# A change to a kernel

A Trainium2 kernel in Tile. Each change is traced through the code before it is run; then its result is given, and at the end why.

## The inputs

From the reference program:

~~~python
kernel_name = 'mk_gnn_resnorm_d1_gnn_r8_98109c'
_drawn_inputs = setup_inputs
def setup_inputs(seed: int=0):
    np.random.seed(seed)
    _w = jnp.asarray
    def _rec_inputs():
        import jax
        import jax.numpy as jnp
        _gk = jax.random.key(seed)
        x = -8.776e-05 + 1 * jax.random.normal(jax.random.fold_in(_gk, 1), (12500, 128), jnp.float32)
        src = jax.random.randint(jax.random.fold_in(_gk, 2), (400000,), 0, 12500, jnp.int32)
        dst = jnp.minimum((12500 * jax.random.uniform(jax.random.fold_in(_gk, 3), (400000,)) ** 2.0).astype(jnp.int32), 99999)
        _o = jnp.argsort(dst, stable=True)
        src = src[_o]
        dst = dst[_o]
        edge_weight = jax.random.uniform(jax.random.fold_in(_gk, 12), (400000,), jnp.float32, 0.0, 12)
        return (x, src, dst, edge_weight)
    x, src, dst, edge_weight = _rec_inputs()
    def _L0_gnn_setup():
        import jax, jax.numpy as jnp
        import numpy as np
        import math
        N_ATOMS = 5000
        HIDDEN = 128
        NUM_RBF = 50
        CUTOFF = 10.0
        N_EDGES = 80000
        key = jax.random.key(seed)
        ks = jax.random.split(key, 12)
        s = lambda fan_in: 1.0 / np.sqrt(fan_in)
        inp = {'h': jax.random.normal(ks[0], (N_ATOMS, HIDDEN), dtype=jnp.float32), 'edge_index': jax.random.randint(ks[1], (2, N_EDGES), 0, N_ATOMS, dtype=jnp.int64), 'distances': jax.random.uniform(ks[2], (N_EDGES,), dtype=jnp.float32) * 12.0, 'fw1': jax.random.uniform(ks[3], (NUM_RBF, HIDDEN), jnp.float32, -s(NUM_RBF), s(NUM_RBF)), 'fb1': jnp.zeros((HIDDEN,), jnp.float32), 'fw2': jax.random.uniform(ks[4], (HIDDEN, HIDDEN), jnp.float32, -s(HIDDEN), s(HIDDEN)), 'fb2': jnp.zeros((HIDDEN,), jnp.float32), 'pw': jax.random.uniform(ks[5], (HIDDEN, HIDDEN), jnp.float32, -s(HIDDEN), s(HIDDEN)), 'pb': jnp.zeros((HIDDEN,), jnp.float32), 'mw1': jax.random.uniform(ks[6], (HIDDEN, HIDDEN), jnp.float32, -s(HIDDEN), s(HIDDEN)), 'mb1': jnp.zeros((HIDDEN,), jnp.float32), 'mw2': jax.random.uniform(ks[7], (HIDDEN, HIDDEN), jnp.float32, -s(HIDDEN), s(HIDDEN)), 'mb2': jnp.zeros((HIDDEN,), jnp.float32)}
        return inp
    _L0_gnn_all = _L0_gnn_setup()
    _L0_gnn_in = {k: v for k, v in _L0_gnn_all.items() if k in ('fw1', 'fb1', 'fw2', 'fb2', 'pw', 'pb', 'mw1', 'mb1', 'mw2', 'mb2')}
    del _L0_gnn_all
    return {'x': x, 'src': src, 'dst': dst, 'edge_weight': edge_weight, 'L0_gnn_fw1': _L0_gnn_in['fw1'], 'L0_gnn_fb1': _L0_gnn_in['fb1'], 'L0_gnn_fw2': _L0_gnn_in['fw2'], 'L0_gnn_fb2': _L0_gnn_in['fb2'], 'L0_gnn_pw': _L0_gnn_in['pw'], 'L0_gnn_pb': _L0_gnn_in['pb'], 'L0_gnn_mw1': _L0_gnn_in['mw1'], 'L0_gnn_mb1': _L0_gnn_in['mb1'], 'L0_gnn_mw2': _L0_gnn_in['mw2'], 'L0_gnn_mb2': _L0_gnn_in['mb2']}
def setup_inputs(seed=0):
    import zlib
    import numpy as np
    out = dict(_drawn_inputs(seed))
    spreads = {'L0_gnn_fb1': (0.0, 0.8),
     'L0_gnn_fb2': (0.0, 0.346),
     'L0_gnn_pb': (0.0, 0.432),
     'L0_gnn_mb1': (0.0, 0.512),
     'L0_gnn_mb2': (0.0, 0.1)}
    factors = {'edge_weight': 4.688, 'L0_gnn_fw1': 8.0, 'L0_gnn_fw2': 7.36, 'L0_gnn_pw': 3.245}
    for name, (base, spread) in spreads.items():
        noise = np.random.default_rng([zlib.crc32(name.encode()), seed]).standard_normal(out[name].shape)
        drawn = base * np.exp(spread * noise) if base else spread * noise
        out[name] = jnp.asarray(drawn.astype(out[name].dtype))
    for name, factor in factors.items():
        out[name] = (out[name] * factor).astype(out[name].dtype)
    return out
~~~

## The kernel

This version passes the check below. Parts that the changes do not touch are left out, as marked.

~~~python
import math
from contextlib import ExitStack
import concourse.bass as bass
import concourse.tile as tile
from concourse import mybir
from concourse.bass import ds
from concourse.masks import make_identity
from concourse._compat import with_exitstack
F32 = mybir.dt.float32
BF16 = mybir.dt.bfloat16
I32 = mybir.dt.int32
AF = mybir.ActivationFunctionType
OP = mybir.AluOpType
AX = mybir.AxisListType
PSUM = bass.MemoryType.PSUM
DRAM = bass.MemoryType.DRAM
P = 128
CUTOFF = 10.0
NUM_RBF = 50
KR = NUM_RBF + 1
LN_EPS = 1e-5
W = 128
QT = 4
QE = QT * P
WS = 500
SB = 14
RB = 8
ROWS = (180, 435, 500, 512, 512, 512, 474)
CAPS = (58, 124, 136, 136, 136, 136, 132)
QB = (0, 7, 26, 48, 70, 93, 115, 141)
NC_ = len(QB) - 1
WIDE_C = 4
NQ = QB[-1]
AHEAD = 3
AHEAD_X = 4
FROM_X = 8
GOT = 8
LATER = 40, 4
CLEARED = 3000
CLEAR_Q = 28
CLEAR_C = 2
PACK_US = 1.5
DONE = (0.162, 5)
NODES = 70
@with_exitstack
def kernel_body(
# ... lines 47 to 59 left out
    mb1: bass.AP,
    mw2: bass.AP,
    mb2: bass.AP,
    out: bass.AP,
):
    nc = tc.nc
    N, H = x.shape
    E = src.shape[0]
    R_MAX = max(ROWS)
    NT = -(-N // P)
    NP = 2 * NQ
    MW = 2 * (NQ * QE + QE)
    CLEAR = (0, 128 * P, 384 * P, MW)
    assert H == P == W and GOT == LATER[1] + 4 and E == P * sum(ROWS) and E % P == 0 and W <= N <= 1 << SB
    assert R_MAX < 1 << (32 - RB - SB) and MW % P == 0 and len(CAPS) == len(ROWS) == NC_
    assert all(cap <= r for cap, r in zip(CAPS, ROWS))
    width = CUTOFF / NUM_RBF * 0.5
    keep = ctx.enter_context(tc.tile_pool(name="keep", bufs=1))
    dram = ctx.enter_context(tc.tile_pool(name="dram", bufs=1, space=DRAM))
    work = ctx.enter_context(tc.tile_pool(name="work", bufs=2))
    ps = ctx.enter_context(tc.tile_pool(name="ps", bufs=2, space=PSUM))
    x_sb = {}
    def load_x(t0, name="x4", bufs=8):
        t = work.tile([P, 4, H], F32, name=name, bufs=bufs)
        node_dma(t0, t, x, False)
        x_sb[t0] = t
    def rows(t0, n=4):
        return [min(P, N - t * P) for t in range(t0, min(t0 + n, NT))]
    def alike(r):
        full = sum(1 for m in r if m == P)
        return [v for v in ((0, full, P), (full, len(r) - full, r[-1])) if v[1]]
    def node_dma(t0, sb, dr, store):
        for a, m, k in alike(rows(t0)):
            d = dr[(t0 + a) * P:(t0 + a) * P + m * k].rearrange("(t p) f -> p t f", p=k)
            s = sb[:k, a:a + m]
            nc.sync.dma_start(d, s) if store else nc.sync.dma_start(s, d)
    raw = {}
    def load_rows(c):
        raw[c] = []
        for name, ap, dt in (("r_d", edge_weight, I32), ("r_dst", dst, I32), ("r_src", src, I32)):
            t = work.tile([P, R_MAX], dt, name=name, bufs=2)[:, :ROWS[c]]
            v = ap[P * sum(ROWS[:c]):P * sum(ROWS[:c + 1])].rearrange("(r l) -> r l", r=P)
            nc.sync.dma_start(t, v if ap is not edge_weight else v.bitcast(I32))
            raw[c].append(t)
    order = ctx.enter_context(tc.manual_schedule())
    ident = keep.tile([P, P], F32, name="ident")
    make_identity(nc, ident)
    iota_i = keep.tile([P, WS], I32, name="iota_i")
    nc.gpsimd.iota(iota_i, pattern=[[1, WS]], base=0, channel_multiplier=0)
    part_i = keep.tile([P, 1], I32, name="part_i")
    nc.gpsimd.iota(part_i, pattern=[[0, 1]], base=0, channel_multiplier=1)
    zero_i = keep.tile([P, 376], I32, name="zero_i")
    nc.gpsimd.memset(zero_i, 0)
    packed = dram.tile([3, MW], I32, name="packed")
    def clear_packed(k, eng):
        a, b = CLEAR[k:k + 2]
        for i in range(3):
            v = packed[i, a:b].rearrange("(p w) -> p w", p=P)
            for w0 in range(0, (b - a) // P, 376):
                n = min(376, (b - a) // P - w0)
                eng.dma_start(v[:, w0:w0 + n], zero_i[:, :n])
    clear_packed(0, nc.gpsimd)
    aggT = keep.tile([P, N], F32, name="aggT")
    to_clear = [(n0, min(n0 + WS, N)) for n0 in range(0, N, WS)]
    def clear(pieces=1, to=N):
        while pieces and to_clear and to_clear[0][0] < to:
            a, b = to_clear.pop(0)
            nc.scalar.activation(aggT[:, a:b], iota_n[:, :b - a], AF.Copy, scale=0.0)
            pieces -= 1
    def row(ap):
        return ap.rearrange("(o f) -> o f", o=1)
    def load(name, shape, ap, eng=nc.sync):
        t = keep.tile(shape, F32, name=name)
        eng.dma_start(t, ap)
        return t
    def load_bias(name, ap, eng=nc.sync):
        return load(name + "_f", [96, H], row(ap).to_broadcast([96, H]), eng)
# ... lines 137 to 139 left out
    for t0 in range(0, 4 * AHEAD_X, 4):
        load_x(t0)
    w1_sb = keep.tile([P, H], F32, name="w1_sb")
    fb2_f, mb1_f, mb2_f = (keep.tile([96, H], F32, name=k) for k in ("fb2_f", "mb1_f", "mb2_f"))
    fw2_sb, mw1_sb, mw2_sb = (keep.tile([H, H], F32, name=k)
# ... lines 145 to 150 left out
    half_pi = keep.tile([P, 1], F32, name="half_pi")
    nc.vector.memset(half_pi, math.pi / 2)
    warm = keep.tile([P, 1], F32, name="warm")
    nc.scalar.copy(warm, half_pi)
    ones = keep.tile([P, P], F32, name="ones")
    nc.vector.memset(ones, 1.0)
    ones_b = keep.tile([96, QE], BF16, name="ones_b")
    nc.vector.memset(ones_b, 1.0)
    bias_b = {}
    for name in ("pb", "fb2", "mb1", "mb2"):
        bias_b[name] = keep.tile([96, 4, H], BF16, name=name + "_b")
        nc.vector.memset(bias_b[name], 0.0)
    took = keep.tile([P, NC_], F32, name="took")
    nc.vector.memset(took, 0.0)
    low = keep.tile([P, NC_], F32, name="low")
    nc.vector.memset(low, 0.0)
    iota_n = keep.tile([P, WS], F32, name="iota_n")
    nc.vector.tensor_copy(iota_n, iota_i)
    part_f = keep.tile([P, 1], F32, name="part_f")
    nc.vector.tensor_copy(part_f, part_i)
    even = keep.tile([64, 64], F32, name="even")
    nc.vector.tensor_copy(even.rearrange("p (m t) -> p m t", t=2),
                          ident[:64, 0:64:2][:, :, None].to_broadcast([64, 32, 2]))
    before = keep.tile([P, P], F32, name="before")
    nc.vector.tensor_scalar(before, iota_n[:, :P], part_f, None, op0=OP.is_gt)
    third, side, end = (keep.tile([P, 1], F32, name=k) for k in ("third", "side", "end"))
    def sides():
        nc.vector.tensor_scalar(third, part_f, -1.0, 1.0 / 3, op0=OP.add, op1=OP.mult)
        for v in (1.5, -1.5):
            nc.vector.tensor_scalar(third, third, v * (1 << 23), None, op0=OP.add)
        nc.vector.scalar_tensor_tensor(side, third, -3.0, part_f, op0=OP.mult, op1=OP.add)
        nc.vector.tensor_scalar(side, side, float(MW), None, op0=OP.mult)
        nc.vector.tensor_scalar(end, part_f, 2.0, float(2 * NQ * QE), op0=OP.mult, op1=OP.add)
    k_f, rbf_scale, rbf_bias = (keep.tile([P, 1], F32, name=k)
                                for k in ("k_f", "rbf_scale", "rbf_bias"))
    def centers():
        nc.vector.tensor_scalar(k_f, part_f, 64.0, -64.0, op0=OP.is_ge, op1=OP.mult)
        nc.vector.tensor_add(k_f, k_f, part_f)
        nc.vector.tensor_scalar(rbf_scale, k_f, float(NUM_RBF), None, op0=OP.is_lt)
        nc.vector.tensor_scalar(rbf_bias, k_f, -CUTOFF / (NUM_RBF - 1), rbf_scale,
                                op0=OP.mult, op1=OP.mult)
    def part_of(name, t, k, less=True):
        p = keep.tile([96, H], BF16, name=f"{name}_p{k}")
        nc.scalar.copy(p, t)
        nc.scalar.copy(bias_b[name][32 * k:32 * k + 1],
                       p[32 * k:32 * k + 1, None, :].to_broadcast([1, 4, H]))
        if k < 2 and less:
            nc.vector.tensor_sub(t, t, p)
        return lambda: nc.vector.tensor_sub(t, t, p)
    def rows_times(to, lT, w, bias_b, r):
        for a, c, m in alike(r):
            nc.tensor.matmul(to[:m, a:a + c, :], ones_b[:, :m], bias_b[:, :c, :], start=True,
                             stop=False)
            for k in range(a, a + c):
                nc.tensor.matmul(to[:m, k, :], lT[:, k * P:k * P + m], w, start=False,
                                 stop=(k == a + c - 1))
    srci = keep.tile([P, NP, 2], I32, name="srci")
    cut = keep.tile([P, NP, 2], F32, name="cut")
    dl = keep.tile([P, NP, 2], F32, name="dl")
    base_i = keep.tile([1, NP], I32, name="base_i")
    cnt = keep.tile([P, NC_], F32, name="cnt")
    span = keep.tile([P, NC_], F32, name="span")
    run = keep.tile([P, 1], F32, name="run")
    bad_i = keep.tile([1, 1], I32, name="bad_i")
    late_f = keep.tile([P, NC_], F32, name="late_f")
    nc.vector.memset(late_f, 0.0)
    lim = keep.tile([64, NC_], F32, name="lim")
    def limits():
        for c in range(NC_):
            nc.vector.tensor_scalar(lim[:, c:c + 1], part_f[:64], float(2 * QB[c] - DONE[1]), 0.0,
                                    op0=OP.add, op1=OP.max)
        nc.vector.scalar_tensor_tensor(lim, lim, DONE[0], lim, op0=OP.mult, op1=OP.mult)
    def done_to(p):
        return int(DONE[0] * max(p - DONE[1], 0) ** 2) - 1
    proj = dram.tile([N, H], F32, name="proj")
    near_d = dram.tile([NP, 2 * P], F32, name="near_d")
    def bank():
        return ps.tile([P, 512], F32, name="bank", bufs=4)
    def twice_silu(ph, s, t):
        nc.scalar.activation(t, ph, AF.Tanh, scale=0.5)
        nc.vector.scalar_tensor_tensor(s, t, 1.0, ph, op0=OP.add, op1=OP.mult)
    def fold(to, d, tmp, tmp_i):
        nc.vector.tensor_scalar(tmp_i, d, 1.0 / (2 * CUTOFF), None, op0=OP.mult)
        nc.vector.scalar_tensor_tensor(to, tmp_i, -2 * CUTOFF, d, op0=OP.mult, op1=OP.add)
        nc.vector.scalar_tensor_tensor(to, to, -1.0, to, op0=OP.mult, op1=OP.max)
        nc.vector.tensor_scalar(tmp, to, -1.0, 2 * CUTOFF, op0=OP.mult, op1=OP.add)
        nc.vector.tensor_tensor(to, to, tmp, OP.min)
    def cosine(to):
        nc.scalar.activation(to, to, AF.Sin, bias=half_pi[:to.shape[0]], scale=-math.pi / CUTOFF)
    LB = RB + SB
    def one(n):
        return 0.14 + 0.00112 * n
    def two_a_cycle(n):
        return 0.13 + 0.0006 * n
    clock = [4.2]
    pool = [0.0]
    there_at = {}
    summed = {}
    awake = [0.0] * NC_
    known = [0]
    fetched = [0]
    most = [FROM_X]
    times = [0]
    def fetches(until, most):
        while fetched[0] < min(most, known[0]) and pool[0] <= until:
            q = fetched[0]
            fetch(q, table=x if q < FROM_X else None)
            pool[0] = max(pool[0], summed.get(q - (GOT if q < sum(LATER) else LATER[1]), 0.0)) + 5.15
            there_at[q] = pool[0] + 2.2
            fetched[0] += 1
    def pack(c):
        if 1 < c < NC_ - 1:
            load_rows(c + 1)
        R, CAP = ROWS[c], CAPS[c]
        bits = (R - 1).bit_length()
        def rowed(dt, name, n=R, bufs=1):
            return work.tile([P, max(n, R_MAX) if n == R else max(CAPS)], dt, name=name,
                             bufs=bufs)[:, :n]
        r_d, r_dst, r_src = raw[c]
        dma = nc.gpsimd if c == 0 else nc.sync
        first = work.tile([P, 1], F32, name="first")
        nc.vector.tensor_copy(first, r_dst[:, 0:1])
# ... lines 273 to 278 left out
        nc.vector.tensor_scalar(cnt[:, c:c + 1], gone[:, R - 1:R], -1.0, float(R),
                                op0=OP.mult, op1=OP.add)
        step = rowed(I32, "step")
        nc.vector.scalar_tensor_tensor(step, drop, 0.0, gone, op0=OP.is_equal, op1=OP.mult)
        yield one(R) + 0.1
        at = bank()
        nc.tensor.matmul(at[:, 0:1], before, cnt[:, c:c + 1], start=True, stop=(c == 0))
        if c:
            nc.tensor.matmul(at[:, 0:1], ones, run, start=False, stop=True)
            nc.vector.tensor_add(run, run, cnt[:, c:c + 1])
        else:
            nc.vector.tensor_copy(run, cnt[:, 0:1])
        rel = rowed(I32, "rel")
# ... lines 292 to 295 left out
        yield two_a_cycle(R)
        nc.vector.tensor_reduce(span[:, c:c + 1], relc, AX.X, OP.max, apply_absolute_value=True)
        yield one(R)
        nodes = rowed(I32, "nodes", bufs=2)
        nc.vector.scalar_tensor_tensor(nodes, rel, SB, r_src, op0=OP.logical_shift_left,
                                       op1=OP.bitwise_or)
        yield one(R)
        nc.vector.scalar_tensor_tensor(nodes, step, LB, nodes, op0=OP.logical_shift_left,
                                       op1=OP.bitwise_or)
        yield one(R)
        for b in range(bits):
            if b == 2:
                at_f = work.tile([P, 1], F32, name="at_f")
                nc.vector.tensor_scalar(at_f, at[:, 0:1], 2.0, end, op0=OP.mult, op1=OP.min)
                at_i = work.tile([P, 1], I32, name="at_i")
                nc.vector.tensor_add(at_i, at_f, side)
                yield 0.4
            k = 1 << b
            n = min(R - k, CAP + sum(1 << j for j in range(b + 1, bits)))
            go = rowed(I32, "go")
            nc.vector.tensor_scalar(go[:, :n + k], nodes[:, :n + k], 31 - LB - b, 31,
# ... lines 317 to 319 left out
            if b < bits - 1:
# ... lines 321 to 326 left out
                nodes = after
            else:
                nc.vector.copy_predicated(nodes[:, :n], m, nodes[:, k:n + k])
            yield one(n)
            nc.vector.copy_predicated(r_d[:, :n], m, r_d[:, k:n + k])
            yield one(n)
        front = nodes[:, :CAP]
        to = rowed(I32, "to", CAP)
        nc.vector.tensor_scalar(to, front, SB, (1 << RB) - 1, op0=OP.logical_shift_right,
                                op1=OP.bitwise_and)
        nc.vector.tensor_scalar(to, to, first, None, op0=OP.add)
# ... lines 338 to 346 left out
        line = work.tile([P, max(CAPS), 2], I32, name="line", bufs=2)[:, :CAP]
# ... lines 348 to 357 left out
        awake[c] = pool[0] + (3.5 if c == 0 else 4.0)
# ... lines 359 to 365 left out
        p0, np_ = 2 * QB[c], 2 * (QB[c + 1] - QB[c])
        pair = work.tile([64, 3, 512], I32, name="pair", bufs=1)
        dma.dma_start(pair[:np_], packed[:, p0 * 512:(p0 + np_) * 512]
                          .rearrange("s (p w) -> p s w", w=512))
        awake[c] = max(awake[c], clock[0]) + 3.5
        yield 0
        def paired(dt, name):
            return work.tile([64, 256], dt, name=name, bufs=1)[:np_]
        length = paired(I32, "length")
        nc.vector.tensor_tensor(pair[:np_, 0], pair[:np_, 0], pair[:np_, 1], OP.bitwise_or)
        nc.vector.tensor_tensor(length, pair[:np_, 0, 1::2], pair[:np_, 2, 1::2], OP.bitwise_or)
        dma.dma_start(near_d[p0:p0 + np_], length.bitcast(F32))
        stored.add(c)
        two = paired(I32, "two")
        nc.vector.tensor_tensor(two, pair[:np_, 0, ::2], pair[:np_, 2, ::2], OP.bitwise_or)
        part = paired(I32, "part")
        nc.vector.tensor_scalar(part, two, SB, (1 << SB) - 1, op0=OP.logical_shift_right,
                                op1=OP.bitwise_and)
        f_src = paired(F32, "f_src")
        if c == NC_ - 1:
            spread = paired(F32, "f_cut")
            nc.vector.scalar_tensor_tensor(spread, two, float(1 << 2 * SB), iota_n[:np_, :256],
                                           op0=OP.is_lt, op1=OP.mult)
            nc.vector.tensor_add(f_src, part, spread)
            nc.vector.tensor_scalar(f_src, f_src, float(N - 1), None, op0=OP.min)
        else:
            nc.vector.tensor_scalar(f_src, part, float(N - 1), None, op0=OP.min)
        yield 2.2
        tp = bank().rearrange("p (f j e) -> p f j e", f=4, j=2)
        def later():
            if c > 1:
                awake[c] = clock[0] + 3.0
            return 0.0 if c > 1 else 0.5
        def to_places(k, f, to):
            for j in range(2):
                nc.tensor.transpose(tp[:, k, j, :np_], f[:, j * P:(j + 1) * P], ident[:np_, :np_])
            yield later()
            nc.vector.tensor_copy(to[:, p0:p0 + np_, :].rearrange("p r j -> p j r"),
                                  tp[:, k, :, :np_])
        yield from to_places(0, f_src, srci)
        clock[0] += 1.2
        if c == 0:
            pool[0] = clock[0] + 0.4
            awake[0] = math.inf
        known[0] = QB[c + 1]
        yield 0
        part = paired(I32, "part")
        nc.vector.tensor_scalar(part, two, (1 << SB) - 1, None, op0=OP.bitwise_and)
        base = work.tile([64, 1], F32, name="base")[:np_]
        nc.vector.tensor_scalar(base, part[:, 0:1], float((CLEARED if c <= CLEAR_C else N) - W),
                                None, op0=OP.min)
        yield 0.6
        if c < WIDE_C:
            nc.tensor.matmul(tp[:np_, 3, 1, 0:1], even[:np_, :np_], base, start=True, stop=True)
            yield later()
            base = work.tile([64, 1], F32, name="base")[:np_]
            nc.vector.tensor_copy(base, tp[:np_, 3, 1, 0:1])
            yield 0.7
        f_dl = paired(F32, "f_dl")
        nc.vector.tensor_scalar(f_dl, part, base, None, op0=OP.subtract)
        yield from to_places(1, f_dl, dl)
        nc.tensor.matmul(tp[0:1, 3, 0, :np_], base, ident[:np_, :np_], start=True, stop=True)
        yield later()
        nc.vector.tensor_copy(base_i[:, p0:p0 + np_], tp[0:1, 3, 0, :np_])
        yield 2.2
        mark = paired(F32, "mark")
        nc.vector.tensor_scalar(mark, two, float(1 << 2 * SB), -1.0, op0=OP.is_ge, op1=OP.mult)
        nc.vector.scalar_tensor_tensor(late_f[:np_, c:c + 1], base, lim[:np_, c:c + 1],
                                       mark[:, 0:1], op0=OP.is_lt, op1=OP.mult)
        f_cut = paired(F32, "f_cut")
        nc.vector.tensor_scalar(f_cut, length.bitcast(F32), -2 * CUTOFF, 2 * CUTOFF,
                                op0=OP.max, op1=OP.min)
        nc.scalar.activation(f_cut, f_cut, AF.Sin, scale=math.pi / (2 * CUTOFF))
        nc.scalar.activation(f_cut, f_cut, AF.Square)
        nc.vector.tensor_reduce(low[:np_, c:c + 1], length.bitcast(F32), AX.X, OP.min)
        yield 1.0
        inside = paired(F32, "inside")
        nc.vector.scalar_tensor_tensor(inside, f_dl, 0.0, mark, op0=OP.is_ge, op1=OP.mult)
        yield 0.42
        nc.vector.scalar_tensor_tensor(inside, f_dl, float(W), inside, op0=OP.is_lt, op1=OP.mult,
                                       accum_out=took[:np_, c:c + 1])
        yield 0.42
        nc.vector.scalar_tensor_tensor(f_cut, f_cut, -1.0, mark, op0=OP.add, op1=OP.mult)
        yield from to_places(2, f_cut, cut)
        yield 1.3
    xT_of = {}
    def turn(t0, x4=None):
        r = [P] * 4 if x4 is not None else rows(t0)
        n = sum(r)
        xp = bank()
        if x4 is None:
            x4 = x_sb.pop(t0)
        for k, m in enumerate(r):
            nc.tensor.transpose(xp[:, k * P:k * P + m], x4[:m, k, :], ident[:m, :m])
        xT = work.tile([P, 4 * P], F32, name="xT", bufs=3)
        nc.scalar.copy(xT[:, :n], xp[:, :n])
        xT_of[t0] = xT
    def project(t0):
        r = rows(t0)
        h = bank().rearrange("p (k f) -> p k f", k=4)
        rows_times(h, xT_of.pop(t0), pw_sb, bias_b["pb"], r)
        hp = work.tile([P, 4, H], F32, name="hp", bufs=3)
        for a, c, m in alike(r):
            nc.scalar.copy(hp[:m, a:a + c], h[:m, a:a + c])
        node_dma(t0, hp, proj, True)
    def multiply(q):
        turn("got", got_of[q])
        h = bank().rearrange("p (k f) -> p k f", k=4)
        rows_times(h, xT_of.pop("got"), pw_sb, bias_b["pb"], [P] * 4)
        nc.scalar.copy(got_of[q], h)
    d_of, rbf_of, ph_of, t_of, s_of, pu_of, got_of, pa_of, hot_of = ({} for _ in range(9))
    quad_sb = [keep.tile([P, QT, H], F32, name=f"quad{k}") for k in range(GOT)]
    def own(q, name, also):
        k = q % (4 if q >= LATER[0] + GOT else 2)
        if k > 1:
            return quad_sb[LATER[1] + 2 * also + k - 2]
        if (name, k) not in own_sb:
            own_sb[name, k] = keep.tile([P, QT, H], F32, name=f"{name}{k}")
        return own_sb[name, k]
    own_sb = {}
    def fetch(q, idx=None, table=None):
        q_at = q if q >= 0 else NQ
        got = quad_sb[q % (GOT if q_at < LATER[0] else LATER[1])]
        for j in range(QT):
            i = srci[:, 2 * q + j // 2, j % 2:j % 2 + 1] if idx is None else idx[:, j:j + 1]
            nc.gpsimd.indirect_dma_start(
                out=got[:, j, :], out_offset=None, in_=proj if table is None else table,
                in_offset=bass.IndirectOffsetOnAxis(ap=i, axis=0))
        got_of[q] = got
    def quads(o):
        return [q for q in (2 * o, 2 * o + 1) if q < NQ]
    def radial(o, lengths, eng=None):
        d = work.tile([P, QE], F32, name="d", bufs=3)
        for h, ap in enumerate(lengths):
            (eng or nc.sync).dma_start(d[h * 64:h * 64 + 64], ap.to_broadcast([64, QE]))
        d_of[o] = d, len(lengths)
    next_o = [0]
    def radials(to):
        while next_o[0] < min(to, -(-NQ // 2)):
            o = next_o[0]
            if not all(chunk_of(q) in stored for q in quads(o)):
                break
            radial(o, [near_d[2 * q:2 * q + 2].rearrange("(o p) e -> o (p e)", o=1)
                       for q in quads(o)])
            next_o[0] += 1
    def chunk_of(q):
        return max(c for c in range(NC_) if QB[c] <= q)
    def basis(o):
        d, n = d_of.pop(o)
        u = n * 64
        rbf = work.tile([P, QE], F32, name="rbf")
        nc.scalar.activation(rbf[:u], d[:u], AF.Square, bias=rbf_bias[:u], scale=rbf_scale[:u])
        nc.scalar.activation(rbf[:u], rbf[:u], AF.Exp, scale=-1.0 / (2.0 * width * width))
        rbf_of[o] = rbf, n
    def first(o):
        rbf, n = rbf_of.pop(o)
        ph = ps.tile([P, 2, QE], F32, name="ph", bufs=1)
        for h in range(n):
            p0 = h * 64
            nc.tensor.matmul(ph[:, h, :], w1_sb[p0:p0 + KR], rbf[p0:p0 + KR], start=True, stop=True)
        ph_of[o] = ph, n
    def tanh(o):
        ph, n = ph_of[o]
        t = work.tile([P, 2, QE], F32, name="t", bufs=1)
        nc.scalar.activation(t[:, :n], ph[:, :n], AF.Tanh, scale=0.5)
        t_of[o] = t
    def silu(o):
        ph, n = ph_of.pop(o)
        s = work.tile([P, 2, QE], F32, name="s")
        nc.vector.scalar_tensor_tensor(s[:, :n], t_of.pop(o)[:, :n], 1.0, ph[:, :n],
                                       op0=OP.add, op1=OP.mult)
        for h in range(n):
            s_of[2 * o + h] = s[:, h]
    def second(q):
        s = s_of.pop(q)
        pu = bank()
        nc.tensor.matmul(pu, ones_b[:, :P], bias_b["fb2"].rearrange("k j f -> k (j f)"), start=True,
                         stop=False)
        for j in range(QT):
            nc.tensor.matmul(pu[:, j * H:(j + 1) * H], s[:, j * P:(j + 1) * P], fw2_h,
                             start=False, stop=(j == QT - 1))
        pu_of[q] = pu
    def message(q):
        msg = own(q, "msg", 0)
        nc.vector.tensor_mul(msg, pu_of.pop(q).rearrange("p (j f) -> p j f", j=QT), got_of.pop(q))
        return msg
    def place(q):
        hot = own(q, "hot", 1)
        for j in range(QT):
            at = 2 * q + j // 2, slice(j % 2, j % 2 + 1)
            nc.vector.tensor_scalar(hot[:, j, :], iota_n[:, :W], dl[:, at[0], at[1]],
                                    cut[:, at[0], at[1]], op0=OP.is_equal, op1=OP.mult)
        hot_of[q] = hot
    def windows(q):
        return 1 if chunk_of(q) < WIDE_C else 2
    def sum_up(q, msg):
        hot = hot_of.pop(q)
        if q % 2 == 0:
            pa_of["two"] = ps.tile([P, 2, 2 * W], F32, name="sums", bufs=2)
        pa = pa_of[q] = pa_of["two"][:, q % 2, :]
        n = QT // windows(q)
        for j in range(QT):
            k = j // n
            nc.tensor.matmul(pa[:, k * W:(k + 1) * W], msg[:, j, :], hot[:, j, :],
                             start=(j % n == 0), stop=(j % n == n - 1))
    bases = {}
    def base_of(q, ks=(0, 1)):
        for k in ks:
            if k == windows(q):
                break
            _, v = nc.values_load_multi_w_load_instructions(
                base_i[0:1, 2 * q + k:2 * q + k + 1], engines=[mybir.EngineType.DVE],
                min_val=0, max_val=N - W,
                skip_runtime_bounds_check_because="bases are destinations, and at most N - W")
            bases[q, k] = v[0]
    def added(q):
        return max((q - 2) // 2 * 2 if q < NQ - 4 else q - 1, 0)
    def add(q):
        pa = pa_of.pop(q)
        for k in range(windows(q)):
            to = aggT[:, ds(bases.pop((q, k)), W)]
            nc.vector.tensor_add(to, to, pa[:, k * W:(k + 1) * W])
    late = {}
    z_of, zs_of, py_of, st_of = {}, {}, {}, {}
    def node_first(t0):
        n = sum(rows(t0))
        pz = bank()
        nc.tensor.matmul(pz[:, :n], bias_b["mb1"][:, 0, :], ones_b[:, :n], start=True, stop=False)
        nc.tensor.matmul(pz[:, :n], mw1_sb, aggT[:, t0 * P:t0 * P + n], start=False, stop=True)
        t = work.tile([P, QE], F32, name="zt", tag="xT", bufs=3)
        nc.scalar.activation(t[:, :n], pz[:, :n], AF.Tanh, scale=0.5)
        z_of[t0] = pz, t
    def node_silu(t0):
        n = sum(rows(t0))
        pz, t = z_of.pop(t0)
        s = work.tile([P, QE], F32, name="zs", tag="hp", bufs=3)
        nc.vector.scalar_tensor_tensor(s[:, :n], t[:, :n], 1.0, pz[:, :n], op0=OP.add, op1=OP.mult)
        zs_of[t0] = s
    def node_second(t0):
        py_of[t0] = bank().rearrange("p (k f) -> p k f", k=4)
        rows_times(py_of[t0], zs_of.pop(t0), late["mw2"], bias_b["mb2"], rows(t0))
    def node_stats(t0, st):
        r = rows(t0)
        y, py = x_sb[t0], py_of.pop(t0)
        for a, c, m in alike(r):
            nc.vector.scalar_tensor_tensor(y[:m, a:a + c], y[:m, a:a + c], 2.0, py[:m, a:a + c],
                                           op0=OP.mult, op1=OP.add)
        for k, m in enumerate(r):
            nc.vector.bn_stats(st[:m, k, :], y[:m, k, :])
    def scales(st, n):
        def tmp(name, dt=F32):
            return work.tile([P, 16], dt, name=name, bufs=1)[:, :n]
        def sts(o, a, v, b, op0, op1):
            nc.vector.scalar_tensor_tensor(o, a, v, b, op0=op0, op1=op1)
        mean, dif, v = tmp("mean"), tmp("dif"), tmp("v")
        nc.vector.tensor_add(mean, st[:, :n, 1], st[:, :n, 4])
        nc.vector.tensor_sub(dif, st[:, :n, 1], st[:, :n, 4])
        sts(dif, dif, 0.25, dif, OP.mult, OP.mult)
        nc.vector.tensor_add(v, st[:, :n, 2], st[:, :n, 5])
        sts(v, v, 1.0 / H, dif, OP.mult, OP.add)
        nc.vector.tensor_scalar(v, v, LN_EPS, None, op0=OP.add)
        g_i, g, w = tmp("g_i", I32), tmp("g"), tmp("w")
        nc.vector.tensor_scalar(g_i, v.bitcast(I32), 1, None, op0=OP.logical_shift_right)
        nc.vector.tensor_scalar(g_i, g_i, -1.0, float(0x5f3759df), op0=OP.mult, op1=OP.add)
        r, by = (work.tile([P, 16], F32, name=k, bufs=2)[:, :n] for k in ("rs", "by"))
        a = g_i.bitcast(F32)
        for k in range(3):
            nc.vector.tensor_mul(g, a, a)
            sts(w, g, -0.5, v, OP.mult, OP.mult)
            sts(r, w, 1.5, a, OP.add, OP.mult)
            a = r
        sts(by, mean, -0.5, r, OP.mult, OP.mult)
        return r, by
    def normalize(t0, rs, by, both=False):
        y = x_sb.pop(t0)
        for k, m in enumerate(rows(t0)):
            if both and k:
                nc.vector.tensor_scalar(y[:m, k, :], y[:m, k, :], rs[:m, k:k + 1], by[:m, k:k + 1],
                                        op0=OP.mult, op1=OP.add)
            else:
                nc.scalar.activation(y[:m, k, :], y[:m, k, :], AF.Identity, bias=by[:m, k:k + 1],
                                     scale=rs[:m, k:k + 1])
        node_dma(t0, y, out, True)
    ready = []
    def scaled(group, st):
        rs, by = scales(st, sum(len(rows(t)) for t in group))
        ready.extend((t, rs[:, t - group[0]:], by[:, t - group[0]:]) for t in group)
    def statistics():
        st = work.tile([P, 16, 6], F32, name="st")
        nc.vector.memset(st, 0.0)
        return st
    def finish(these, have=()):
        every = list(have) + these
        for t0 in every[:4]:
            if t0 not in x_sb:
                load_x(t0)
        for k, t0 in enumerate(every):
            if k + 4 < len(every) and every[k + 4] not in x_sb:
                load_x(every[k + 4])
            if k % 4 == 0:
                st = statistics()
            for t1 in every[len(have) if k == 0 else k + 2:k + 3]:
                if t1 not in have:
                    node_first(t1)
            if k == 0 and not have:
                node_silu(t0)
            node_second(t0)
# ... lines 673 to 675 left out
            if k % 4 == 3 or k + 1 == len(every):
                scaled(every[k // 4 * 4:k + 1], st)
            if ready and k + 1 < len(every):
                normalize(*ready.pop(0))
        while ready:
            normalize(*ready.pop(0), both=True)
    begin, at_q = {}, NODES
    for t0 in range(0, NT, 4):
        while done_to(2 * added(at_q)) < min((t0 + 4) * P, N) and at_q < NQ:
            at_q += 1
        if at_q + 2 > NQ:
            break
        begin[t0] = at_q
        at_q += 3
    last = [t0 for t0 in begin if begin[t0] + 3 >= NQ]
    early = [t0 for t0 in begin if t0 not in last]
    def nodes(q):
        if ready:
            normalize(*ready.pop(0))
        for k, t0 in enumerate(early + last):
            if begin[t0] - 8 == q:
                load_x(t0)
            if begin[t0] + 3 == q and t0 in early:
                if k % 4 == 0:
                    st_of[0] = statistics()
                node_stats(t0, st_of[0][:, k % 4 * 4:])
                if k % 4 == 3 or k + 1 == len(early):
                    scaled(early[k // 4 * 4:k + 1], st_of[0])
            if begin[t0] + 2 == q and t0 in early:
                node_second(t0)
            if begin[t0] == q:
                node_first(t0)
            if begin[t0] + 1 == q:
                node_silu(t0)
        if q == NQ - 4:
            for t0 in range(0, NT, 4):
                if t0 not in begin:
                    load_x(t0)
    st_of = {}
    def count():
        miss = keep.tile([P, 5], F32, name="miss")
# ... lines 717 to 722 left out
        nc.vector.tensor_scalar(miss[:, 2:3], miss[:, 2:3], 0.0, None, op0=OP.is_lt)
        nc.vector.tensor_reduce(miss[:, 3:4], low, AX.X, OP.min)
        nc.vector.tensor_scalar(miss[:, 3:4], miss[:, 3:4], -2 * CUTOFF, None, op0=OP.is_lt)
        cp = bank()
        nc.tensor.matmul(cp[:1, :4], ones[:, 0:1], miss[:, :4], start=True, stop=True)
        nc.vector.tensor_reduce(miss[0:1, 4:5], cp[:1, :4], AX.X, OP.add)
        nc.vector.tensor_copy(bad_i, miss[0:1, 4:5])
    stored = set()
    chunks = [pack(c) for c in range(NC_)]
    todo = list(range(NC_))
    tiles = list(range(0, NT, 4))
    def go_on(c):
        v = next(chunks[c], None)
        if v is None:
            todo.remove(c)
        else:
            clock[0] += v
    def pack_until(us, among=2):
        while clock[0] < us and todo and todo[0] < among:
            have = [c for c in todo[:2] if c < among]
            c = next((c for c in have if awake[c] <= clock[0]), None)
            if c is None:
                clock[0] = min([us] + [awake[c] for c in have])
            else:
                go_on(c)
    def multiplies(until):
        while times[0] < min(FROM_X, fetched[0]) and there_at[times[0]] <= until:
            multiply(times[0])
            times[0] += 1
    go_on(0)
    part_of("pb", pb_f, 0)
    go_on(0)
# ... lines 755 to 764 left out
    for k, t0 in enumerate(tiles):
# ... lines 766 to 795 left out
    fw2_h = keep.tile([H, H], F32, name="fw2_h")
# ... lines 797 to 807 left out
    for q in range(NQ):
        while todo and todo[0] <= chunk_of(min(q + 3, NQ - 1)):
            go_on(todo[0])
        nodes(q)
        most[0] = min(NQ, max(min(q + GOT, sum(LATER)), q + LATER[1]))
        fetches(clock[0], most[0])
        fetches(math.inf, min(NQ, q + AHEAD + 1))
        assert fetched[0] > min(NQ - 1, q + AHEAD)
        multiplies(max(clock[0], there_at[min(q + 1, NQ - 1)]))
        if q >= CLEAR_Q:
            clear()
        if loads_later and q >= 8:
            nc.sync.dma_start(*loads_later.pop(0))
        radials(q // 2 + 5)
        if q % 2 and q + 3 < NQ:
            tanh((q + 3) // 2)
        if q % 2 == 0 and 0 < q < NQ - 4:
            first(q // 2 + 2)
        if q % 2 and q + 5 < NQ:
            basis((q + 5) // 2)
        if q + 2 < NQ:
            second(q + 2)
        msg = message(q)
        sum_up(q, msg)
        now = range(added(q), added(q + 1))
        for k in now:
            base_of(k, (0,))
        if q + 1 < NQ:
            place(q + 1)
        for k in now:
            base_of(k, (1,))
            add(k)
        if q % 2 and q + 3 < NQ:
            silu((q + 3) // 2)
        clock[0] = max(clock[0], there_at[q])
        summed[q] = clock[0] + 0.7
        clock[0] += (3.1 if q % 2 else 1.9) + 0.3 * (windows(q) - 1)
        if q == 1:
            clear_packed(2, nc.sync)
        if q + 1 < NQ:
            pack_until(max(there_at[q + 1], clock[0] + PACK_US), NC_)
        if NODES - 8 <= q < NODES - 2:
            part_of(*(("mb1", mb1_f) if q < NODES - 5 else ("mb2", mb2_f)), (q - NODES + 8) % 3)
        elif q == NODES - 2:
            late["mw2"] = mw2_h = keep.tile([H, H], F32, name="mw2_h")
# ... lines 853 to 862 left out
    with tc.If(total > 0):
        nc.vector.memset(aggT, 0.0)
        def again(e0, seen):
            def column(ap, dt, name):
                t = work.tile([P, QT], dt, name=name, bufs=1)
                nc.sync.dma_start(t, ap[ds(e0, QE)].rearrange("(j p) -> p j", p=P))
                return t
            idx = column(src, I32, "idx")
            loc_i = column(dst, I32, "loc_i")
            lengths = column(edge_weight, F32, "lengths")
            loc = work.tile([P, QT], F32, name="loc", bufs=1)
            nc.vector.tensor_copy(loc, loc_i)
            wgt = work.tile([P, QT], F32, name="wgt", bufs=1)
            near = work.tile([P, QT], F32, name="near", bufs=1)
            nc.vector.tensor_scalar(near, lengths, CUTOFF, 0.5, op0=OP.is_le, op1=OP.mult)
            if seen:
                nc.vector.memset(near[:, :seen], 0.0)
            fold(wgt, lengths, work.tile([P, QT], F32, name="fold_f", bufs=1),
                 work.tile([P, QT], I32, name="fold_i", bufs=1))
            cosine(wgt)
            nc.vector.scalar_tensor_tensor(wgt, wgt, 1.0, near, op0=OP.add, op1=OP.mult)
            fetch(-2, idx)
            radial(-1, [edge_weight[ds(e0, QE)].rearrange("(o e) -> o e", o=1)])
            basis(-1)
            first(-1)
            tanh(-1)
            silu(-1)
            second(-2)
            u = own(0, "msg", 0)
            for j in range(QT):
                nc.vector.tensor_scalar(u[:, j, :], pu_of[-2][:, j * H:(j + 1) * H],
                                        wgt[:, j:j + 1], None, op0=OP.mult)
            msg = own(1, "msg", 0)
            nc.vector.tensor_mul(msg, u, got_of.pop(-2))
            for n0 in range(0, N, WS):
                n = min(WS, N - n0)
                at = work.tile([P, QT], F32, name="at")
                nc.vector.tensor_scalar(at, loc, float(-n0), None, op0=OP.add)
                pa = bank()
                for j in range(QT):
                    hot = work.tile([P, WS], F32, name="hot_all", tag="d", bufs=3)
                    nc.vector.tensor_scalar(hot[:, :n], iota_n[:, :n], at[:, j:j + 1],
                                            None, op0=OP.is_equal)
                    nc.tensor.matmul(pa[:, :n], msg[:, j, :], hot[:, :n],
                                     start=(j == 0), stop=(j == QT - 1))
                nc.vector.tensor_add(aggT[:, n0:n0 + n], aggT[:, n0:n0 + n], pa[:, :n])
        with tc.For_i(0, E // QE, 1) as g:
            again(g * QE, 0)
        if E % QE:
            again(E - QE, QT - E % QE // P)
        finish(tiles)
_INS = ["x", "src", "dst", "edge_weight", "L0_gnn_fw1", "L0_gnn_fb1", "L0_gnn_fw2", "L0_gnn_fb2",
        "L0_gnn_pw", "L0_gnn_pb", "L0_gnn_mw1", "L0_gnn_mb1", "L0_gnn_mw2", "L0_gnn_mb2"]
def kernel(**inputs):
    import numpy as _np
    import concourse.bacc as _bacc
    import concourse.tile as _tile
    from concourse import mybir as _mybir
    from concourse.bass_utils import run_bass_kernel_spmd as _run
    nc = _bacc.Bacc("TRN2", target_bir_lowering=False, num_devices=1)
    arrays, args = {}, []
    for name in _INS:
        a = _np.ascontiguousarray(inputs[name])
        arrays[f"in_{name}_dram"] = a
        args.append(nc.dram_tensor(f"in_{name}_dram", a.shape, _mybir.dt.from_np(a.dtype), kind="ExternalInput").ap())
    shape = tuple(_np.shape(inputs["x"]))
    args.append(nc.dram_tensor("out_0_dram", shape, _mybir.dt.float32, kind="ExternalOutput").ap())
# ... lines 930 to 934 left out
~~~

## The check

Each version is built for the chip and then run in the instruction-level simulator with its race detector on. The run must end, and the outputs must be finite and agree with the reference within bounds. A version can fail by a data race, a semaphore race, a deadlock, NaN or inf, wrong values, a read of memory that it has not written, or a refusal by the build. The simulator fills memory that was never written with NaN and refuses most reads of bytes that still belong to an earlier tile. Tile gives a tile its slot at its first write; tiles of one tag take their slots in the order in which the code first writes them, while other ready work may be reordered; a deadlock over slots is found when the kernel is built.

## Change 1, to the kernel above

~~~diff
--- before.py
+++ after.py
@@ -35,7 +35,7 @@
 AHEAD_X = 4
 FROM_X = 8
 GOT = 8
-LATER = 40, 4
+LATER = 26, 4
 CLEARED = 3000
 CLEAR_Q = 28
 CLEAR_C = 2
@@ -224,8 +224,12 @@
         return int(DONE[0] * max(p - DONE[1], 0) ** 2) - 1
     proj = dram.tile([N, H], F32, name="proj")
     near_d = dram.tile([NP, 2 * P], F32, name="near_d")
+    free = [ps.tile([P, 512], F32, name=f"bank{k}", bufs=1) for k in range(4)]
+    held = []
     def bank():
-        return ps.tile([P, 512], F32, name="bank", bufs=4)
+        while not free:
+            go_on(held[0])
+        return free.pop(0)
     def twice_silu(ph, s, t):
         nc.scalar.activation(t, ph, AF.Tanh, scale=0.5)
         nc.vector.scalar_tensor_tensor(s, t, 1.0, ph, op0=OP.add, op1=OP.mult)
@@ -282,6 +286,7 @@
         nc.vector.scalar_tensor_tensor(step, drop, 0.0, gone, op0=OP.is_equal, op1=OP.mult)
         yield one(R) + 0.1
         at = bank()
+        held.append(c)
         nc.tensor.matmul(at[:, 0:1], before, cnt[:, c:c + 1], start=True, stop=(c == 0))
         if c:
             nc.tensor.matmul(at[:, 0:1], ones, run, start=False, stop=True)
@@ -307,6 +312,8 @@
             if b == 2:
                 at_f = work.tile([P, 1], F32, name="at_f")
                 nc.vector.tensor_scalar(at_f, at[:, 0:1], 2.0, end, op0=OP.mult, op1=OP.min)
+                held.remove(c)
+                free.append(at)
                 at_i = work.tile([P, 1], I32, name="at_i")
                 nc.vector.tensor_add(at_i, at_f, side)
                 yield 0.4
@@ -391,18 +398,26 @@
         else:
             nc.vector.tensor_scalar(f_src, part, float(N - 1), None, op0=OP.min)
         yield 2.2
-        tp = bank().rearrange("p (f j e) -> p f j e", f=4, j=2)
+        def turned():
+            t = bank()
+            held.append(c)
+            return t, t.rearrange("p (j e) -> p j e", j=2)
+        def back(t):
+            held.remove(c)
+            free.append(t)
         def later():
             if c > 1:
-                awake[c] = clock[0] + 3.0
+                awake[c] = clock[0] + 5.0
             return 0.0 if c > 1 else 0.5
-        def to_places(k, f, to):
+        def to_places(f, to):
+            t, tp = turned()
             for j in range(2):
-                nc.tensor.transpose(tp[:, k, j, :np_], f[:, j * P:(j + 1) * P], ident[:np_, :np_])
+                nc.tensor.transpose(tp[:, j, :np_], f[:, j * P:(j + 1) * P], ident[:np_, :np_])
             yield later()
             nc.vector.tensor_copy(to[:, p0:p0 + np_, :].rearrange("p r j -> p j r"),
-                                  tp[:, k, :, :np_])
-        yield from to_places(0, f_src, srci)
+                                  tp[:, :, :np_])
+            back(t)
+        yield from to_places(f_src, srci)
         clock[0] += 1.2
         if c == 0:
             pool[0] = clock[0] + 0.4
@@ -416,17 +431,21 @@
                                 None, op0=OP.min)
         yield 0.6
         if c < WIDE_C:
-            nc.tensor.matmul(tp[:np_, 3, 1, 0:1], even[:np_, :np_], base, start=True, stop=True)
+            t, tp = turned()
+            nc.tensor.matmul(tp[:np_, 0, 0:1], even[:np_, :np_], base, start=True, stop=True)
             yield later()
             base = work.tile([64, 1], F32, name="base")[:np_]
-            nc.vector.tensor_copy(base, tp[:np_, 3, 1, 0:1])
+            nc.vector.tensor_copy(base, tp[:np_, 0, 0:1])
+            back(t)
             yield 0.7
         f_dl = paired(F32, "f_dl")
         nc.vector.tensor_scalar(f_dl, part, base, None, op0=OP.subtract)
-        yield from to_places(1, f_dl, dl)
-        nc.tensor.matmul(tp[0:1, 3, 0, :np_], base, ident[:np_, :np_], start=True, stop=True)
+        yield from to_places(f_dl, dl)
+        t, tp = turned()
+        nc.tensor.matmul(tp[0:1, 0, :np_], base, ident[:np_, :np_], start=True, stop=True)
         yield later()
-        nc.vector.tensor_copy(base_i[:, p0:p0 + np_], tp[0:1, 3, 0, :np_])
+        nc.vector.tensor_copy(base_i[:, p0:p0 + np_], tp[0:1, 0, :np_])
+        back(t)
         yield 2.2
         mark = paired(F32, "mark")
         nc.vector.tensor_scalar(mark, two, float(1 << 2 * SB), -1.0, op0=OP.is_ge, op1=OP.mult)
@@ -446,7 +465,7 @@
                                        accum_out=took[:np_, c:c + 1])
         yield 0.42
         nc.vector.scalar_tensor_tensor(f_cut, f_cut, -1.0, mark, op0=OP.add, op1=OP.mult)
-        yield from to_places(2, f_cut, cut)
+        yield from to_places(f_cut, cut)
         yield 1.3
     xT_of = {}
     def turn(t0, x4=None):
@@ -459,20 +478,25 @@
             nc.tensor.transpose(xp[:, k * P:k * P + m], x4[:m, k, :], ident[:m, :m])
         xT = work.tile([P, 4 * P], F32, name="xT", bufs=3)
         nc.scalar.copy(xT[:, :n], xp[:, :n])
+        free.append(xp)
         xT_of[t0] = xT
     def project(t0):
         r = rows(t0)
-        h = bank().rearrange("p (k f) -> p k f", k=4)
+        b = bank()
+        h = b.rearrange("p (k f) -> p k f", k=4)
         rows_times(h, xT_of.pop(t0), pw_sb, bias_b["pb"], r)
         hp = work.tile([P, 4, H], F32, name="hp", bufs=3)
         for a, c, m in alike(r):
             nc.scalar.copy(hp[:m, a:a + c], h[:m, a:a + c])
+        free.append(b)
         node_dma(t0, hp, proj, True)
     def multiply(q):
         turn("got", got_of[q])
-        h = bank().rearrange("p (k f) -> p k f", k=4)
+        b = bank()
+        h = b.rearrange("p (k f) -> p k f", k=4)
         rows_times(h, xT_of.pop("got"), pw_sb, bias_b["pb"], [P] * 4)
         nc.scalar.copy(got_of[q], h)
+        free.append(b)
     d_of, rbf_of, ph_of, t_of, s_of, pu_of, got_of, pa_of, hot_of = ({} for _ in range(9))
     quad_sb = [keep.tile([P, QT, H], F32, name=f"quad{k}") for k in range(GOT)]
     def own(q, name, also):
@@ -547,7 +571,9 @@
         pu_of[q] = pu
     def message(q):
         msg = own(q, "msg", 0)
-        nc.vector.tensor_mul(msg, pu_of.pop(q).rearrange("p (j f) -> p j f", j=QT), got_of.pop(q))
+        pu = pu_of.pop(q)
+        nc.vector.tensor_mul(msg, pu.rearrange("p (j f) -> p j f", j=QT), got_of.pop(q))
+        free.append(pu)
         return msg
     def place(q):
         hot = own(q, "hot", 1)
@@ -600,16 +626,19 @@
         pz, t = z_of.pop(t0)
         s = work.tile([P, QE], F32, name="zs", tag="hp", bufs=3)
         nc.vector.scalar_tensor_tensor(s[:, :n], t[:, :n], 1.0, pz[:, :n], op0=OP.add, op1=OP.mult)
+        free.append(pz)
         zs_of[t0] = s
     def node_second(t0):
-        py_of[t0] = bank().rearrange("p (k f) -> p k f", k=4)
-        rows_times(py_of[t0], zs_of.pop(t0), late["mw2"], bias_b["mb2"], rows(t0))
+        py_of[t0] = bank()
+        rows_times(py_of[t0].rearrange("p (k f) -> p k f", k=4), zs_of.pop(t0), late["mw2"], bias_b["mb2"], rows(t0))
     def node_stats(t0, st):
         r = rows(t0)
-        y, py = x_sb[t0], py_of.pop(t0)
+        y, b = x_sb[t0], py_of.pop(t0)
+        py = b.rearrange("p (k f) -> p k f", k=4)
         for a, c, m in alike(r):
             nc.vector.scalar_tensor_tensor(y[:m, a:a + c], y[:m, a:a + c], 2.0, py[:m, a:a + c],
                                            op0=OP.mult, op1=OP.add)
+        free.append(b)
         for k, m in enumerate(r):
             nc.vector.bn_stats(st[:m, k, :], y[:m, k, :])
     def scales(st, n):
@@ -685,27 +714,27 @@
             at_q += 1
         if at_q + 2 > NQ:
             break
-        begin[t0] = at_q
+        begin[t0] = [at_q + k for k in ((0, 2, 3, 5) if NODES + 24 < at_q < NQ - 8 else (0, 1, 2, 3))]
         at_q += 3
-    last = [t0 for t0 in begin if begin[t0] + 3 >= NQ]
+    last = [t0 for t0 in begin if begin[t0][3] >= NQ]
     early = [t0 for t0 in begin if t0 not in last]
     def nodes(q):
         if ready:
             normalize(*ready.pop(0))
         for k, t0 in enumerate(early + last):
-            if begin[t0] - 8 == q:
+            if begin[t0][0] - 5 == q:
                 load_x(t0)
-            if begin[t0] + 3 == q and t0 in early:
+            if begin[t0][3] == q and t0 in early:
                 if k % 4 == 0:
                     st_of[0] = statistics()
                 node_stats(t0, st_of[0][:, k % 4 * 4:])
                 if k % 4 == 3 or k + 1 == len(early):
                     scaled(early[k // 4 * 4:k + 1], st_of[0])
-            if begin[t0] + 2 == q and t0 in early:
+            if begin[t0][2] == q and t0 in early:
                 node_second(t0)
-            if begin[t0] == q:
+            if begin[t0][0] == q:
                 node_first(t0)
-            if begin[t0] + 1 == q:
+            if begin[t0][1] == q:
                 node_silu(t0)
         if q == NQ - 4:
             for t0 in range(0, NT, 4):
@@ -726,6 +755,7 @@
         cp = bank()
         nc.tensor.matmul(cp[:1, :4], ones[:, 0:1], miss[:, :4], start=True, stop=True)
         nc.vector.tensor_reduce(miss[0:1, 4:5], cp[:1, :4], AX.X, OP.add)
+        free.append(cp)
         nc.vector.tensor_copy(bad_i, miss[0:1, 4:5])
     stored = set()
     chunks = [pack(c) for c in range(NC_)]
@@ -825,9 +855,9 @@
             first(q // 2 + 2)
         if q % 2 and q + 5 < NQ:
             basis((q + 5) // 2)
+        msg = message(q)
         if q + 2 < NQ:
             second(q + 2)
-        msg = message(q)
         sum_up(q, msg)
         now = range(added(q), added(q + 1))
         for k in now:
@@ -892,6 +922,7 @@
             for j in range(QT):
                 nc.vector.tensor_scalar(u[:, j, :], pu_of[-2][:, j * H:(j + 1) * H],
                                         wgt[:, j:j + 1], None, op0=OP.mult)
+            free.append(pu_of.pop(-2))
             msg = own(1, "msg", 0)
             nc.vector.tensor_mul(msg, u, got_of.pop(-2))
             for n0 in range(0, N, WS):
@@ -906,6 +937,7 @@
                     nc.tensor.matmul(pa[:, :n], msg[:, j, :], hot[:, :n],
                                      start=(j == 0), stop=(j == QT - 1))
                 nc.vector.tensor_add(aggT[:, n0:n0 + n], aggT[:, n0:n0 + n], pa[:, :n])
+                free.append(pa)
         with tc.For_i(0, E // QE, 1) as g:
             again(g * QE, 0)
         if E % QE:
~~~

### Trace

1. Hunks in order.
- `LATER = 26, 4`: quad buffers reused modulo 4 from q = 26.
- `free`/`held`: four PSUM tiles `bank0..bank3`, bufs=1, replace tag `bank` with bufs=4. A trace-time free list hands them out, and `go_on(held[0])` runs when it is empty.
- `pack`: `at` is returned at b == 2. `turned`/`back` take one bank per transpose, and `later()` sleeps 5.0 instead of 3.0.
- `turn`, `project`, `multiply`, `message`, `node_silu`, `node_stats`, `count`, `again`: each appends its bank after the last read.
- `begin[t0]` becomes four steps, (0,2,3,5) when 94 < at_q < 133. The `x4` load moves from begin-8 to begin-5.
- `message(q)` now comes before `second(q + 2)`.

2. Are the PSUM tiles ordered? Each bank is a tracked tile that lives throughout. A new first matmul follows the old reader in code order, and Tile orders WAR and WAW by access history. In `multiply`, `free.append(b)` follows `nc.scalar.copy(got_of[q], h)`. In `node_silu` the append follows the DVE read. Four banks, two for `sums` ([P,2,256] F32 = 2 KiB each) and one or two for `ph` (2 x 512 F32 = 4 KiB = two banks) total 8. PSUM fits.

3. Can `bank()` re-enter a running generator? `held.append(c)` comes after `bank()` returns, and a chunk holds no bank when it asks for one: `at` goes back at b == 2 and each `turned` has its `back`. So `held[0]` is the other chunk, and it is suspended at a yield. Between `to_places(f_dl, dl)` and the next `turned()` the bank just returned is available. This closes.

4. Can `free` and `held` both be empty? Entering q, pu(q) and pu(q+1) hold two banks. `message(q)` frees one before `second(q + 2)` takes one. A wide tile at b holds pz over b..b+2 and py over b+3..b+5, and the next tile takes pz at b+3 or later. Peak is 2 + 2 = 4, only past q = 94. A chunk still packing then could find none. Gathers are spaced 5.15 in the model and each q spends about 2.5, so roughly 2.6 per q remain for packing. A chunk costs about 38, so chunk 6 should be packed well before q = 94. The margin is an estimate because some yields are left out.

5. Quad reuse with `LATER[0]` = 26: `own` uses `quad_sb[4..7]` once q >= 34. Gathers from q = 26 use `quad_sb[0..3]`, and the last user of 4..7 is q = 25, consumed by `message(25)`. `fetches` allows up to max(min(q+8, 30), q+4), so gather 29 may be traced when q = 21. It writes `quad_sb[1]`, whose previous user is q = 25, not yet consumed. Is that possible? `most` at q = 21 is min(29, 30) = 29, exclusive, so gathers up to 28 can be traced. Gather 26 uses slot 2, last user 18. Gather 27 uses slot 3, user 19. Gather 28 uses slot 0, user 24 (24 % 8 = 0), unconsumed at q = 21. The same formula with 40 gives: 42 % 4 = 2, user 34; 43 uses 3, user 35; 40 uses 0, user 32; 41 uses 1, user 33. The bound there is 44, so at most 43.

6. Redoing step 5: sum(LATER) is now 26 + 4 = 30, so min(q+8, 30) allows gathers up to 29. Slots by q % 8: 24 is slot 0, 25 slot 1, 18 slot 2, 19 slot 3. Gather 28 (28 % 4 = 0) overwrites slot 0 of q = 24, and 26 % 4 = 2, 27 % 4 = 3. If gather 28 is traced before `message(24)`, the latter reads q = 28's rows, finite but wrong. `got_of[24]` is only a reference to the same buffer. The guard is pool time: `pool[0] <= until` and `summed.get(q - 4)`. `summed[24]` is absent before iteration 24, and `get` then gives 0.0, so no hold. Whether it is traced that early depends on how far gathers run ahead. At 5.15 per gather the loop is gather-bound and `pool[0] <= clock[0]` keeps gathers about AHEAD + 1 beyond q. The forced call gives q+3 only. Gather 28 would need a lead of 5 at q = 23. This is possible but not shown.

7. Live `x4` tiles, bufs=8. `begin` is worked out with done_to = int(0.162*(p-5)^2)-1 and p = 2*added(q). N = 12500 gives NT = 98 and 25 groups. Spacing 3 from 70 holds through the 13th (106: 6674 >= 6656). Then 110, 114, 118, 122, 125, 128. For the 20th, q = 131 gives 10205 < 10240, so 132. The 21st is 135 (10865 >= 10752). The 22nd is 138, where added(138) = 137 gives 11721 >= 11264. The next at_q is 141 and breaks. So `begin` has 22 entries, `last` is the one at 138, `early` has 21 (indices 0..20), and three groups (t0 = 88, 92, 96) remain.

8. Index 19 begins at 132. `94 < 132 < 133` holds, so its steps are [132, 134, 135, 137]. `node_stats` and `scaled(early[16:20])` happen in `nodes(137)`, after the `if ready: normalize` at its head has found `ready` empty (indices 12..15 were scaled at 123 and normalized by 127). Live at that point: 16, 17, 18, 19 (in `ready`), 20 (loaded at 130) and 21 (loaded at 133). That is six.

9. The same call then reaches `if q == NQ - 4:` (137) and loads t0 = 88, 92, 96: 6 + 3 = 9 tiles of tag `x4` with 8 slots. The ninth load's first write needs index 16's slot. That slot is released after `normalize` of 16, which the code places at the head of `nodes(138)` and which ends with `node_dma(t0, y, out, True)` on nc.sync. Under `manual_schedule` the load stands on the same sync queue ahead of that store. The load waits for the store and the store stands behind the load.

10. Does the count hold for the old version? There index 19 had stats at 135, 16 was normalized at 136 and 17 at 137, leaving 18, 19, 20, 21 plus 3 = 7. It fitted. Mid-run in the new version: group begins B..B+9, wide stats end at B+14, normalizing starts at B+15, and the ninth load is at B+19. That fits too. Only q = 137 overflows.

11. Remaining places: at these q `normalize` has the only release, and no printed line frees an `x4` slot between 133 and 138. In `finish` the bank counts stay within 4 on the printed lines (partly left out). `count` frees its bank.

12. Ranking: the slot cycle on `x4` at q = 137 follows from constants alone and is found at build time. The early overwrite of step 6 is only possible and would show only in a run. Forecast: the build should report a deadlock over the `x4` slots.

Verdict before the run: it deadlocks (chance of passing: 6 in 100).

### Result

The version deadlocked.

~~~text
DeadlockException: Deadlock detected!
Tile x4_7763 (needed by I-7764, InstDMACopy from kernel.py::95) is waiting for a slot of tag 'x4' (without tag= or offset=, a tile's tag is its name) of pool 'work' (bufs=8); all of that tag's slots are held by x4_6749, x4_6893, x4_7050, x4_7256, x4_7405, x4_7535, x4_7759, x4_7761.
If the tiles on a line above must be live at the same time, raise bufs= for their tag or give some of them another tag.
  line 962, in kernel: with _tile.TileContext(nc) as tc:
~~~

## Trying a fix

Steps 8 and 9 found it: `x4_7763`, the third load at `NQ - 4`, waits for a ninth slot; the message lists eight holders. Step 8's group at 132 must leave the wide steps. Separately, step 6's early gather 28 is barred by ending the eight-deep lead at 28.

~~~diff
--- before.py
+++ after.py
@@ -715,5 +715,5 @@
         if at_q + 2 > NQ:
             break
-        begin[t0] = [at_q + k for k in ((0, 2, 3, 5) if NODES + 24 < at_q < NQ - 8 else (0, 1, 2, 3))]
+        begin[t0] = [at_q + k for k in ((0, 2, 3, 5) if NODES + 24 < at_q < NQ - 9 else (0, 1, 2, 3))]
         at_q += 3
     last = [t0 for t0 in begin if begin[t0][3] >= NQ]
@@ -840,5 +840,5 @@
             go_on(todo[0])
         nodes(q)
-        most[0] = min(NQ, max(min(q + GOT, sum(LATER)), q + LATER[1]))
+        most[0] = min(NQ, max(min(q + GOT, LATER[0] // GOT * GOT + LATER[1]), q + LATER[1]))
         fetches(clock[0], most[0])
         fetches(math.inf, min(NQ, q + AHEAD + 1))
~~~

The group at 132 gets its statistics at 135, so two `normalize` calls precede the loads at 137: four live tiles plus three make seven of eight. Its banks overlap the group at 128 only at 132, reaching four. Gather 28 cannot precede iteration 25, after `message(24)`, while the forced lead of `AHEAD` still fits. What remains is a fault in values or ordering that the build stop hid, likely small since tracing had already completed. Chance of passing: 85 in 100.

The patched version passed the check.

The pass confirms that the slot cycle is gone; the patched version was not run on a chip. It cures the build fault and gives up the wide steps of the group at 132. Whether gather 28 ever came early was not shown, and the `most[0]` edit was not tested alone. `fetches` still looks up `summed[20]` and `summed[21]` for gathers 28 and 29, whose buffers gathers 24 and 25 used; `q < sum(LATER)` there remains to mend.

## Why change 1 failed

A tag has `bufs` slots. Where the order of the instructions on an engine is kept, a tile that needs one more slot must not be written ahead of a later instruction on the same engine that alone frees that slot. The rule comes from the message and from `bufs=8` on tag `x4`. Before the change every group in `early` had its statistics at its begin + 3, so two tiles of the last full batch were normalized before the three loads at `NQ - 4`.

A second rule bears on step 6: a buffer reused by a later gather needs that gather placed after the last reader of the old one. Before the change `LATER[0]` was 40, a multiple of `GOT`, which kept the two numberings of the buffers aligned.

On a chip. The build stops while the instructions are being ordered, so no program exists and nothing reaches a chip.

The trace in hindsight. The forecast was right. Steps 8 and 9 decided it.

Step 5, "the last user of 4..7 is q = 25": it is 23, since 25 % 8 = 1.

Step 6, "`summed.get(q - 4)`": gather 28 is below 30, so it looks up `summed[20]`. "A lead of 5 at q = 23": a lead of 4 at q = 24 suffices, because `fetches` precedes `message(24)` and `most` is 30.

Step 7, "10865": the value is 10866.

The early overwrite of `quad_sb[0]` by gather 28, and likewise that of `quad_sb[1]` by gather 29 before `message(25)`, which step 6 leaves out, stay possible in the failing version (not run). In the patched version the loop's `most[0]` is at most 28 through q = 24, which keeps gather 28 behind `message(24)`, and 29 at q = 25, which keeps gather 29 behind `message(25)`. Step 4's packing margin was a guess that rested on left-out lines.

To carry over. When a change stretches a pipeline's stages or moves its loads, count the live tiles of each tag at every iteration, above all where a tail burst of loads meets a batch whose release has just slipped past it.
